# A change to a kernel

A Trainium2 kernel in Tile for eight cores. Each change is traced through the code before it is run; then its result is given, and at the end why.

## The inputs

From the reference program:

~~~python
kernel_name = 'mk_seq_postln_d1_jaxref_r4_feef26'
_drawn_inputs = setup_float32
def setup_float32(seed: int=0):
    np.random.seed(seed)
    _w = jnp.asarray
    def _L0_attn_setup():
        import jax, jax.numpy as jnp
        import numpy as np
        B, N, C = (8, 1024, 256)
        key = jax.random.key(0)
        k1, k2, k3 = jax.random.split(key, 3)
        x = jax.random.normal(k1, (B, N, C), dtype=jnp.float32)
        w_qkv = jax.random.normal(k2, (3 * C, C), dtype=jnp.float32) * C ** (-0.5)
        w_conv1 = jax.random.normal(k3, (C,), dtype=jnp.float32) * C ** (-0.5)
        return {'x': x, 'w_qkv': w_qkv, 'w_conv1': w_conv1}
    _L0_attn_in = _L0_attn_setup()
    def _L0_ffn_setup():
        import jax, jax.numpy as jnp
        import numpy as np
        D = 256
        H = 192
        E = 8
        K = 2
        NS = 2
        ROUTE_SCALE = 1.0
        def _gated_mlp(x, w1, w2):
            h = x @ w1.T
            y, g = jnp.split(h, 2, axis=-1)
            return y * jax.nn.silu(g) @ w2.T
        key = jax.random.key(0)
        ks = jax.random.split(key, 6)
        s = 0.02
        return {'x': jax.random.normal(ks[0], (2, 256, D), jnp.float32), 'gate_w': jax.random.normal(ks[1], (E, D), jnp.float32) * s, 'W1': jax.random.normal(ks[2], (E, 2 * H, D), jnp.float32) * s, 'W2': jax.random.normal(ks[3], (E, D, H), jnp.float32) * s, 'Ws1': jax.random.normal(ks[4], (2 * NS * H, D), jnp.float32) * s, 'Ws2': jax.random.normal(ks[5], (D, NS * H), jnp.float32) * s}
    _L0_ffn_in = _L0_ffn_setup()
    _d = {'L0_attn_x': _L0_attn_in['x'], 'L0_attn_w_qkv': _L0_attn_in['w_qkv'], 'L0_attn_w_conv1': _L0_attn_in['w_conv1'], 'L0_ffn_gate_w': _L0_ffn_in['gate_w'], 'L0_ffn_W1': _L0_ffn_in['W1'], 'L0_ffn_W2': _L0_ffn_in['W2'], 'L0_ffn_Ws1': _L0_ffn_in['Ws1'], 'L0_ffn_Ws2': _L0_ffn_in['Ws2']}
    _x0 = _d['L0_attn_x']
    _d['L0_attn_x'] = jax.random.normal(jax.random.fold_in(jax.random.key(0), 1), (2, 2048, 256), dtype=_x0.dtype)
    del _x0
    return _d
def setup_float32(seed=0):
    import zlib
    import numpy as np
    out = dict(_drawn_inputs(seed))
    spreads = {}
    factors = {'L0_ffn_gate_w': 8.0,
     'L0_ffn_W1': 8.0,
     'L0_ffn_W2': 8.0,
     'L0_ffn_Ws1': 2.875,
     'L0_ffn_Ws2': 2.794}
    for name, (base, spread) in spreads.items():
        noise = np.random.default_rng([zlib.crc32(name.encode()), seed]).standard_normal(out[name].shape)
        drawn = base * np.exp(spread * noise) if base else spread * noise
        out[name] = jnp.asarray(drawn.astype(out[name].dtype))
    for name, factor in factors.items():
        out[name] = (out[name] * factor).astype(out[name].dtype)
    return out
def setup_inputs():
    return {k: jnp.asarray(v).astype(jnp.bfloat16) for k, v in setup_float32(0).items()}
~~~

## The kernel

This version passes the check below.

~~~python
import ml_dtypes
import numpy as np
import concourse.tile as tile
from concourse import mybir
import concourse.bass as bass
import concourse.bass_isa as bass_isa
from concourse.replica_groups import get_cc_xor_peer_info
F32 = mybir.dt.float32
BF = mybir.dt.bfloat16
AF = mybir.ActivationFunctionType
ALU = mybir.AluOpType
AX = mybir.AxisListType
def input_shard_spec():
    return {
        "L0_attn_x": ("core_a", ("core_b", "hbm"), None),
        "L0_ffn_W1": (("core_a", "core_b"), None, "hbm"),
        "L0_ffn_W2": (("core_a", "core_b"), "hbm", None),
    }
def kernel(tc, ins, outs):
    nc = tc.nc
    x = ins["L0_attn_x"][:, :, :]
    wqkv = ins["L0_attn_w_qkv"][:, :]
    wc1 = ins["L0_attn_w_conv1"][:]
    gw = ins["L0_ffn_gate_w"]
    W1 = ins["L0_ffn_W1"]
    W2 = ins["L0_ffn_W2"]
    Ws1 = ins["L0_ffn_Ws1"][:, :]
    Ws2 = ins["L0_ffn_Ws2"][:, :]
    out = outs[0][:, :, :]
    NB = -1.0e30
    EPS = 1e-5
    tblnp = np.zeros((8, 128, 16), np.float32)
    for c in range(8):
        for q in range(8):
            own = (q // 4) == (c // 4)
            tblnp[c, :, q] = 0.0 if own else NB
            tblnp[c, :, 8 + q] = 1.0 if own else 0.0
    tbl_d = nc.inline_tensor(tblnp, name="own_sel_table")
    id_d = nc.inline_tensor(np.eye(128).astype(ml_dtypes.bfloat16), name="own_ident")
    from contextlib import ExitStack
    es = ExitStack()
    with es:
        cst = es.enter_context(tc.tile_pool(name="cst", bufs=1))
        wkl = es.enter_context(tc.tile_pool(name="wkl", bufs=12))
        dr = es.enter_context(tc.tile_pool(name="dr", bufs=1, space=bass.MemoryType.DRAM))
        wk = es.enter_context(tc.tile_pool(name="wk", bufs=4))
        pbig = es.enter_context(tc.tile_pool(name="pbig", bufs=4, space=bass.MemoryType.PSUM))
        pz = es.enter_context(tc.tile_pool(name="pz", bufs=1, space=bass.MemoryType.PSUM))
        psm = es.enter_context(tc.tile_pool(name="psm", bufs=2, space=bass.MemoryType.PSUM))
        ident = cst.tile([128, 128], BF, name="ident")
        cw = cst.tile([128, 2], BF, name="cw")
        x_sb = cst.tile([128, 4, 256], BF, name="x_sb")
        wq = cst.tile([128, 6, 256], BF, name="wq")
        wqv = wqkv.rearrange("(k p) d -> p k d", p=128)
        xv = x.flatten().rearrange("(p i d) -> p i d", p=128, i=4)
        nc.sync.dma_start(out=wq[:, 0:2, :], in_=wqkv[0:256, :].rearrange("(p k) d -> p k d", k=2))
        nc.scalar.dma_start(out=cw[:], in_=wc1.rearrange("(p k) -> p k", k=2))
        nc.sync.dma_start(out=x_sb[:, 0:2, :], in_=xv[:, 0:2, :])
        nc.sync.dma_start(out=x_sb[:, 2:4, :], in_=xv[:, 2:4, :])
        nc.sync.dma_start(out=ident[:], in_=id_d[:, :])
        nc.sync.dma_start(out=wq[:, 2:4, :], in_=wqv[:, 2:4, :])
        ws1n = cst.tile([128, 2, 768], BF, name="ws1n")
        w1n = cst.tile([128, 2, 384], BF, name="w1n")
        for e in range(2):
            nc.sync.dma_start(out=w1n[64 * e:64 * e + 64, :, :], in_=W1[e, :, :].rearrange("(s p j) d -> p s (j d)", s=2, p=64))
        nc.sync.dma_start(out=ws1n[:], in_=Ws1.rearrange("(s p j) d -> p s (j d)", s=2, p=128))
        spid = nc.sync.partition_id()
        tbl = cst.tile([128, 16], F32, name="tbl")
        nc.sync.dma_start(out=tbl[:], in_=tbl_d[:, :, :][bass.ds(spid, 1), :, :].rearrange("o r f -> (o r) f"))
        nc.sync.dma_start(out=wq[:, 4:6, :], in_=wqv[:, 4:6, :])
        gwn = cst.tile([128, 256], BF, name="gwn")
        nc.vector.memset(gwn[:], 0.0)
        nc.sync.dma_start(out=gwn[0:8, :], in_=gw[:, :])
        w2n = cst.tile([128, 2, 192], BF, name="w2n")
        ws2n = cst.tile([128, 2, 384], BF, name="ws2n")
        nc.scalar.preload_act_table_set("natural_log_exp_and_others")
        recv1 = cst.tile([128, 8, 2], F32, name="recv1")
        w1all = cst.tile([128, 8, 768], BF, name="w1all")
        w2all = cst.tile([128, 8, 384], BF, name="w2all")
        recvm = cst.tile([128, 8, 1], F32, name="recvm")
        recva = cst.tile([128, 8, 3], F32, name="recva")
        every = [cst.tile([128, 8, 256], BF, name="every%d" % i) for i in range(4)]
        cc = es.enter_context(tc.collective(
            replica_groups=[list(range(8))],
            shared_outs=[recv1[:], recvm[:], recva[:], w1all[:], w2all[:]] + [e[:] for e in every], sems=10))
        ET = mybir.EngineType
        es.enter_context(tc.manual_schedule(engines={ET.PE, ET.Activation, ET.DVE, ET.Pool}))
        ones = cst.tile([128, 512], BF, name="ones")
        nc.vector.memset(ones[:], 1.0)
        wd = cst.tile([128, 4, 128], BF, name="wd")
        nc.vector.memset(wd[:], 0.0)
        nhalf = cst.tile([128, 1], F32, name="nhalf")
        nc.vector.memset(nhalf[:], -0.5)
        om = cst.tile([128, 128], BF, name="om")
        nc.vector.memset(om[:], -1.0 / 256.0)
        dum = cst.tile([128, 1], F32, name="dum")
        nc.gpsimd.partition_all_reduce(dum[:], nhalf[:], 128, bass_isa.ReduceOp.max)
        warm = pz.tile([128, 512], F32, name="z1")
        for n in (512, 512, 512, 256):
            nc.tensor.matmul(warm[:, 0:n], lhsT=ones[:, 0:128], rhs=ones[:, 0:n], start=True, stop=True)
        def evac(dst, src, eng):
            if eng == "v":
                nc.vector.tensor_copy(dst, src)
            else:
                nc.scalar.copy(dst, src)
        def transposes(dst, blocks, eng):
            n = len(blocks)
            pt = pbig.tile([128, n, 128], BF, name="big")
            for i, b in enumerate(blocks):
                nc.tensor.transpose(pt[:, i, :b.shape[0]], b, ident[:b.shape[0], :b.shape[0]])
            evac(dst, pt[:], eng)
        xT = cst.tile([128, 2, 512], BF, name="xT")
        xcT = cst.tile([128, 2, 512], BF, name="xcT")
        wkT = cst.tile([128, 2, 2, 128], BF, name="wkT")
        wvT = cst.tile([128, 2, 2, 128], BF, name="wvT")
        gwT = cst.tile([128, 2, 8], BF, name="gwT")
        gwf = cst.tile([128, 2, 8], F32, name="gwf")
        gwc = cst.tile([128, 2, 2, 8], BF, name="gwc")
        ws1T = cst.tile([128, 2, 768], BF, name="ws1T")
        ws2T = cst.tile([128, 2, 384], BF, name="ws2T")
        w1m = cst.tile([128, 768], BF, name="w1m")
        w2m = cst.tile([128, 384], BF, name="w2m")
        def w1b(p, k, j, s):
            c = (3 * s + j) * 128
            return ws1T[:, k, c:c + 128] if p == 4 else w1all[:, 2 * p + k, c:c + 128]
        def w2b(p, j):
            c = 128 * j
            return ws2T[:, :, c:c + 128] if p == 4 else w2all[:, 2 * p:2 * p + 2, c:c + 128]
        yq = cst.tile([128, 15, 512], BF, name="yq")
        cy = cst.tile([128, 12], F32, name="cy")
        xs = cst.tile([128, 2, 512], BF, name="xs")
        order = [4, 0, 1, 2, 3]
        def u_wk(eng):
            transposes(wkT[:].rearrange("p a b c -> p (a b) c"),
                       [wq[:, 2 + kc, 128 * kd:128 * kd + 128] for kd in range(2) for kc in range(2)], eng)
        def u_ws1(s, eng):
            pt = pbig.tile([128, 2, 384], BF, name="big")
            for kd in range(2):
                for j in range(3):
                    nc.tensor.transpose(pt[:, kd, 128 * j:128 * j + 128], ws1n[:, s, 256 * j + 128 * kd:256 * j + 128 * kd + 128], ident[:])
            evac(ws1T[:, :, 384 * s:384 * s + 384], pt[:], eng)
        def u_ws2(eng):
            transposes(ws2T[:].rearrange("p k (j d) -> p (k j) d", j=3),
                       [ws2n[:, kd, :].rearrange("p (q j) -> p q j", j=3)[:, :, j] for kd in range(2) for j in range(3)], eng)
        def u_w1(s, eng):
            transposes(w1m[:, 384 * s:384 * s + 384].rearrange("p (b q) -> p b q", q=128),
                       [w1n[:, s, 128 * j:128 * j + 128] for j in range(3)], eng)
        def u_w2(eng):
            transposes(w2m[:].rearrange("p (j d) -> p j d", j=3),
                       [w2n[:].rearrange("p e (q j) -> p e q j", j=3)[:, :, :, j] for j in range(3)], eng)
        LATE = {12, 13, 14}
        BIAS = {10, 11}
        ypt = {}
        def u_ym(n, ks=(0, 1)):
            p, j = order[n // 3], n % 3
            if 0 in ks:
                ypt[n] = pz.tile([128, 512], F32, name="z1") if n == 11 else pbig.tile([128, 512], F32, name="big")
            for k in ks:
                nc.tensor.matmul(ypt[n][:], lhsT=w1b(p, k, j, 0), rhs=(xs if n in LATE else xcT)[:, k, :], start=(k == 0), stop=(k == 1))
        def u_ye(n, eng):
            yp = ypt[n]
            if n in BIAS:
                nc.scalar.activation(yq[:, n, :], yp[:], AF.Identity, bias=cy[:, n:n + 1], scale=1.0)
            else:
                evac(yq[:, n, :], yp[:], eng)
        def u_y(n, eng):
            u_ym(n)
            u_ye(n, eng)
        st1 = cst.tile([128, 4, 6], F32, name="st1")
        mv1 = cst.tile([128, 4, 2], F32, name="mv1")
        vxe = cst.tile([128, 4], F32, name="vxe")
        def u_xst(i):
            nc.vector.bn_stats(st1[:, i, :], x_sb[:, i, :])
        def u_xagg():
            for i in range(4):
                nc.vector.bn_aggr(mv1[:, i, :], st1[:, i, :])
            nc.vector.tensor_scalar(vxe[:].unsqueeze(2), mv1[:, :, 1:2], EPS, None, op0=ALU.add)
        gps = []
        def u_gwt():
            gps.append(pbig.tile([128, 2, 128], BF, name="big"))
            for k in range(2):
                nc.tensor.transpose(gps[0][:, k, :], gwn[:, 128 * k:128 * k + 128], ident[:])
        def u_gw():
            nc.vector.tensor_copy(gwT[:], gps[0][:, :, 0:8])
        xgp = []
        def u_gwc1():
            gm_ps = psm.tile([128, 8], F32, name="sm")
            xgp.append(gm_ps)
            for k in range(2):
                nc.tensor.matmul(gm_ps[:], lhsT=om[:], rhs=gwT[:, k, :], start=(k == 0), stop=(k == 1))
        def u_gwc2():
            nc.vector.tensor_tensor(out=gwf[:], in0=gwT[:], in1=xgp[0][:].unsqueeze(1).to_broadcast([128, 2, 8]), op=ALU.add)
            nc.vector.tensor_copy(gwc[:, 0, :, :], gwf[:])
            nc.vector.tensor_tensor(out=gwc[:, 1, :, :], in0=gwf[:], in1=gwc[:, 0, :, :], op=ALU.subtract)
        def u_xg():
            xg_ps = pz.tile([128, 4, 8], F32, name="z0")
            xgp.append(xg_ps)
            for i in range(4):
                for n, (k, h) in enumerate(kh):
                    nc.tensor.matmul(xg_ps[:, i, :], lhsT=xT[:, k, 128 * i:128 * i + 128], rhs=gwc[:, h, k, :],
                                     start=(i == 0 and n == 0), stop=False, skip_group_check=True)
        nwsb = cst.tile([128, 2], BF, name="nwsb")
        wvp = []
        def u_wv1():
            pt = pbig.tile([128, 2, 2, 128], BF, name="big")
            wvp.append(pt)
            for kd in range(2):
                for kc in range(2):
                    nc.tensor.transpose(pt[:, kd, kc, :], wq[:, 4 + kc, 128 * kd:128 * kd + 128], ident[:])
        def u_wv2():
            nc.scalar.copy(wvT[:], wvp[0][:])
        def u_wvm():
            nw_ps = psm.tile([128, 2], F32, name="sm")
            for kd in range(2):
                for kc in range(2):
                    nc.tensor.matmul(nw_ps[:, kd:kd + 1], lhsT=wq[:, 4 + kc, 128 * kd:128 * kd + 128], rhs=om[:, 0:1], start=(kc == 0), stop=(kc == 1))
            wvp.append(nw_ps)
        def u_wvm2():
            nc.vector.tensor_copy(nwsb[:], wvp[1][:])
        def u_xT(k, eng):
            transposes(xT[:, k, :].rearrange("p (b c) -> p b c", c=128), [x_sb[:, i, 128 * k:128 * k + 128] for i in range(4)], eng)
        kh = [(k, h) for k in range(2) for h in range(2)]
        def split(dst, src, scale=None):
            if scale is None:
                nc.vector.tensor_copy(dst[:, :, 0:1], src.unsqueeze(2))
                nc.vector.tensor_tensor(out=dst[:, :, 1:2], in0=src.unsqueeze(2), in1=dst[:, :, 0:1], op=ALU.subtract)
            else:
                nc.vector.tensor_scalar(dst[:, :, 0:1], src.unsqueeze(2), scale, None, op0=ALU.mult)
                nc.vector.scalar_tensor_tensor(out=dst[:, :, 1:2], in0=src.unsqueeze(2), scalar=scale, in1=dst[:, :, 0:1],
                                               op0=ALU.mult, op1=ALU.subtract)
        ub = psm.tile([128, 256], F32, name="sm")
        for k in range(2):
            nc.tensor.matmul(ub[:], lhsT=cw[:, k:k + 1].to_broadcast([128, 128]), rhs=wq[:, k, :], start=(k == 0), stop=(k == 1))
        agent = cst.tile([128, 4], F32, name="agent")
        scr = cst.tile([128, 4, 256], F32, name="scr")
        for i in range(4):
            nc.vector.tensor_tensor_reduce(out=scr[:, i, :], in0=x_sb[:, i, :], in1=ub[:], scale=1.0 / 16.0, scalar=0.0,
                                           op0=ALU.mult, op1=ALU.add, accum_out=agent[:, i:i + 1])
        u_xT(0, "a")
        u_xT(1, "a")
        u_wk("a")
        agb = cst.tile([128, 4, 2], BF, name="agb")
        split(agb, agent[:])
        scol_ps = psm.tile([128, 2], F32, name="sm")
        for k in range(2):
            for h in range(2):
                for i in range(4):
                    nc.tensor.matmul(scol_ps[:, k:k + 1], lhsT=x_sb[:, i, 128 * k:128 * k + 128], rhs=agb[:, i, h:h + 1],
                                     start=(i == 0 and h == 0), stop=(i == 3 and h == 1))
        u_xst(0)
        scol = cst.tile([128, 2, 2], BF, name="scol")
        split(scol, scol_ps[:])
        mn_ps = pz.tile([128, 512], F32, name="z1")
        for k in range(2):
            nc.tensor.matmul(mn_ps[:], lhsT=om[:], rhs=xT[:, k, :], start=(k == 0), stop=(k == 1))
        klp = psm.tile([128, 2], F32, name="sm")
        for c in range(2):
            for n, (k, h) in enumerate(kh):
                nc.tensor.matmul(klp[:, c:c + 1], lhsT=wkT[:, k, c, :], rhs=scol[:, k, h:h + 1], start=(n == 0), stop=(n == 3))
        kl_sb = cst.tile([128, 2], F32, name="kl_sb")
        nc.vector.tensor_copy(kl_sb[:], klp[:])
        inc1 = cc.remote_dma_broadcast_einops(recv1[:], kl_sb[:], remote_sem=cc.sems[0], repeat="R p f -> S p R f")
        cc.wait_inc(cc.sems[0], inc1, acquire=[recv1[:]])
        u_w1(0, "a")
        u_ws1(0, "a")
        u_wv1()
        u_wv2()
        u_w1(1, "a")
        def u_xc(k):
            nc.vector.tensor_tensor(out=xcT[:, k, :], in0=xT[:, k, :], in1=mn_ps[:], op=ALU.add)
        u_xc(0)
        def send_w1(g):
            sl = slice(384 * g, 384 * g + 384)
            incw = cc.remote_dma_broadcast_einops(w1all[:, :, sl], w1m[:, sl], remote_sem=cc.sems[(7, 9)[g]], repeat="R p f -> S p R f")
            cc.wait_inc(cc.sems[(7, 9)[g]], incw, acquire=[w1all[:, :, sl]])
        def send_w2():
            incw2 = cc.remote_dma_broadcast_einops(w2all[:], w2m[:], remote_sem=cc.sems[8], repeat="R p f -> S p R f")
            cc.wait_inc(cc.sems[8], incw2, acquire=[w2all[:]])
        send_w1(0)
        klw = cst.tile([128, 2, 8], F32, name="klw")
        nc.vector.tensor_tensor(out=klw[:], in0=recv1[:].rearrange("p r c -> p c r"),
                                in1=tbl[:, 8:16].unsqueeze(1).to_broadcast([128, 2, 8]), op=ALU.mult)
        klc = cst.tile([128, 2], F32, name="klc")
        nc.vector.tensor_reduce(out=klc[:].unsqueeze(2), in_=klw[:], axis=AX.X, op=ALU.add)
        km1 = cst.tile([128, 1], F32, name="km1")
        nc.vector.tensor_reduce(out=km1[:], in_=klc[:], axis=AX.X, op=ALU.max)
        nc.vector.memset(w2n[:, 0, 0:1], 0.0)
        nc.vector.memset(ws2n[:, 0, 0:1], 0.0)
        nc.sync.dma_start(out=w2n[:], in_=W2[:, :, :].rearrange("e p h -> p e h"))
        nc.sync.dma_start(out=ws2n[:], in_=Ws2.rearrange("(k p) h -> p k h", p=128))
        u_xc(1)
        kmx = cst.tile([128, 1], F32, name="kmx")
        nc.gpsimd.partition_all_reduce(kmx[:], km1[:], 128, bass_isa.ReduceOp.max)
        kld = cst.tile([128, 2], F32, name="kld")
        nc.vector.tensor_scalar(kld[:], klc[:], kmx[:], None, op0=ALU.subtract)
        kw = pz.tile([128, 512], F32, name="z0")
        nc.tensor.matmul(kw[:], lhsT=ones[:, 0:128], rhs=ones[:], start=True, stop=True)
        u_ym(0)
        ecol = cst.tile([128, 2], F32, name="ecol")
        nc.scalar.activation(ecol[:], kld[:], AF.Exp)
        ecb = cst.tile([128, 2, 2], BF, name="ecb")
        split(ecb, ecol[:])
        u_xst(1)
        u_gwt()
        u_ye(0, "a")
        u_gw()
        u_ym(1)
        b_ps = psm.tile([128, 3], F32, name="sm")
        for kd in range(2):
            for n, (k, h) in enumerate(kh):
                nc.tensor.matmul(b_ps[:, kd:kd + 1], lhsT=wq[:, 4 + k, 128 * kd:128 * kd + 128], rhs=ecb[:, k, h:h + 1], start=(n == 0), stop=(n == 3))
        for n, (k, h) in enumerate(kh):
            nc.tensor.matmul(b_ps[:, 2:3], lhsT=ones[:, 0:128], rhs=ecb[:, k, h:h + 1], start=(n == 0), stop=(n == 3))
        bb = cst.tile([128, 2, 2], BF, name="bb")
        split(bb, b_ps[:, 0:2])
        rin = cst.tile([128, 1], F32, name="rin")
        nc.vector.reciprocal(rin[:], b_ps[:, 2:3])
        u_xst(2)
        u_ye(1, "a")
        u_ws1(1, "a")
        l_ps = psm.tile([128, 4], F32, name="sm")
        for i in range(4):
            for n, (k, h) in enumerate(kh):
                nc.tensor.matmul(l_ps[:, i:i + 1], lhsT=xT[:, k, 128 * i:128 * i + 128], rhs=bb[:, k, h:h + 1], start=(n == 0), stop=(n == 3))
        lm = cst.tile([128, 1], F32, name="lm")
        nc.vector.tensor_reduce(out=lm[:], in_=l_ps[:], axis=AX.X, op=ALU.max)
        u_xst(3)
        gm = cst.tile([128, 1], F32, name="gm")
        nc.gpsimd.partition_all_reduce(gm[:], lm[:], 128, bass_isa.ReduceOp.max)
        nlm = cst.tile([128, 1], F32, name="nlm")
        nc.vector.tensor_scalar(nlm[:], gm[:], rin[:], -1.0, op0=ALU.mult, op1=ALU.mult)
        u_gwc1()
        u_gwc2()
        u_ym(2)
        u_ym(3)
        u_ym(4)
        u_ym(5)
        u_ye(2, "a")
        pf = cst.tile([128, 4], F32, name="pf")
        nc.scalar.activation(pf[:], l_ps[:], AF.Exp, bias=nlm[:], scale=rin[:])
        pc = cst.tile([128, 4, 2], BF, name="pc")
        split(pc, pf[:])
        u_xagg()
        incm = cc.remote_dma_broadcast_einops(recvm[:], nlm[:], remote_sem=cc.sems[1], repeat="R p f -> S p R f")
        cc.wait_inc(cc.sems[1], incm, acquire=[recvm[:]])
        u_ye(3, "a")
        u_ye(4, "a")
        u_w2("a")
        u_ye(5, "a")
        yps = psm.tile([128, 3, 2], F32, name="sm")
        for k in range(2):
            for i in range(4):
                nc.tensor.matmul(yps[:, k, :], lhsT=x_sb[:, i, 128 * k:128 * k + 128], rhs=pc[:, i, :], start=(i == 0), stop=(i == 3))
        for i in range(4):
            nc.tensor.matmul(yps[:, 2, :], lhsT=ones[:, 0:128], rhs=pc[:, i, :], start=(i == 0), stop=(i == 3))
        avs = cst.tile([128, 3], F32, name="avs")
        nc.vector.tensor_reduce(out=avs[:].unsqueeze(2), in_=yps[:], axis=AX.X, op=ALU.add)
        inca = cc.remote_dma_broadcast_einops(recva[:], avs[:], remote_sem=cc.sems[2], repeat="R p f -> S p R f")
        cc.wait_inc(cc.sems[2], inca, acquire=[recva[:]])
        send_w1(1)
        send_w2()
        mm = cst.tile([128, 8], F32, name="mm")
        nc.vector.scalar_tensor_tensor(out=mm[:], in0=recvm[:].rearrange("p r o -> p (r o)"), scalar=-1.0, in1=tbl[:, 0:8], op0=ALU.mult, op1=ALU.add)
        nM = cst.tile([128, 1], F32, name="nM")
        nc.vector.tensor_reduce(out=nM[:], in_=mm[:], axis=AX.X, op=ALU.max, negate=True)
        wall = cst.tile([128, 8], F32, name="wall")
        nc.scalar.activation(wall[:], mm[:], AF.Exp, bias=nM[:], scale=1.0)
        u_ws2("v")
        u_wvm()
        u_y(6, "a")
        u_xg()
        u_y(7, "a")
        ycw = cst.tile([128, 3, 8], F32, name="ycw")
        nc.vector.tensor_tensor(out=ycw[:], in0=recva[:].rearrange("p r c -> p c r"),
                                in1=wall[:].unsqueeze(1).to_broadcast([128, 3, 8]), op=ALU.mult)
        yc = cst.tile([128, 3], F32, name="yc")
        nc.vector.tensor_reduce(out=yc[:].unsqueeze(2), in_=ycw[:], axis=AX.X, op=ALU.add)
        u_wvm2()
        yb = cst.tile([128, 2, 2], BF, name="yb")
        split(yb, yc[:, 0:2])
        ac_ps = psm.tile([128, 2], F32, name="sm")
        for c in range(2):
            for n, (k, h) in enumerate(kh):
                nc.tensor.matmul(ac_ps[:, c:c + 1], lhsT=wvT[:, k, c, :], rhs=yb[:, k, h:h + 1], start=(n == 0), stop=False)
            for k in range(2):
                nc.tensor.matmul(ac_ps[:, c:c + 1], lhsT=nwsb[:, k:k + 1].to_broadcast([128, 128]), rhs=yb[:, k, 0:1], start=False, stop=(k == 1))
        avcb = cst.tile([128, 2, 2], BF, name="avcb")
        rtot = cst.tile([128, 1], F32, name="rtot")
        nc.vector.reciprocal(rtot[:], yc[:, 2:3])
        split(avcb, ac_ps[:], rtot[:])
        avcol = cst.tile([128, 2], F32, name="avcol")
        nc.vector.tensor_scalar(avcol[:], ac_ps[:], rtot[:], None, op0=ALU.mult)
        u_y(8, "a")
        q_ps = psm.tile([128, 20], F32, name="sm")
        for i in range(4):
            for k in range(2):
                nc.tensor.matmul(q_ps[:, i:i + 1], lhsT=xT[:, k, 128 * i:128 * i + 128], rhs=avcb[:, k, 0:1], start=(k == 0), stop=(k == 1))
        for k in range(2):
            nc.tensor.matmul(q_ps[:, 4:5], lhsT=avcb[:, k, 0:1].to_broadcast([128, 128]), rhs=avcb[:, k, 0:1], start=(k == 0), stop=(k == 1))
        var = cst.tile([128, 4], F32, name="var")
        nc.vector.scalar_tensor_tensor(out=var[:], in0=q_ps[:, 0:4], scalar=2.0 / 256.0, in1=vxe[:], op0=ALU.mult, op1=ALU.add)
        mva = cst.tile([128, 1], F32, name="mva")
        nc.vector.tensor_scalar(mva[:], q_ps[:, 4:5], 1.0 / 256.0, None, op0=ALU.mult)
        ev = cst.tile([128, 4], F32, name="ev")
        xga = xgp[1]
        for n, (k, h, g) in enumerate([(k, h, g) for k in range(2) for h, g in ((0, 0), (0, 1), (1, 0))]):
            nc.tensor.matmul(xga[:], lhsT=avcb[:, k, h:h + 1].to_broadcast([128, 128]),
                             rhs=gwc[:, g, k, :].unsqueeze(1).to_broadcast([128, 4, 8]), start=False, stop=(n == 5), skip_group_check=True)
        lnv = cst.tile([128, 4], F32, name="lnv")
        nc.scalar.activation(lnv[:], var[:], AF.Ln, bias=mva[:], scale=1.0)
        R = cst.tile([128, 4], F32, name="R")
        nc.scalar.activation(R[:], lnv[:], AF.Exp, scale=-0.5)
        m8 = cst.tile([128, 4, 8], F32, name="m8")
        df = cst.tile([128, 4, 8], F32, name="df")
        dfr = cst.tile([128, 4, 8], F32, name="dfr")
        msk = cst.tile([128, 4, 8], F32, name="msk")
        for i in range(4):
            nc.vector.max(out=m8[:, i, :], in_=xga[:, i, :])
        nc.vector.tensor_tensor(out=df[:], in0=xga[:], in1=m8[:, :, 0:1].to_broadcast([128, 4, 8]), op=ALU.subtract)
        u_ym(9)
        for n in range(12):
            p, j = order[n // 3], n % 3
            for k in range(2):
                nc.tensor.matmul(q_ps[:, 5 + n:6 + n], lhsT=w1b(p, k, j, 0), rhs=avcb[:, k, 0:1], start=(k == 0), stop=(k == 1))
        dg = cst.tile([128, 4, 128], BF, name="dg")
        nc.scalar.activation(dg[:, 1, :], ident[:], AF.Copy, scale=R[:, 1:2])
        nc.vector.tensor_scalar(dg[:, 0, :], ident[:], R[:, 0:1], None, op0=ALU.mult)
        nc.vector.tensor_tensor(out=dfr[:], in0=df[:], in1=R[:].unsqueeze(2).to_broadcast([128, 4, 8]), op=ALU.mult)
        ex = cst.tile([128, 4, 8], F32, name="ex")
        u_ye(9, "a")
        nc.scalar.activation(ex[:], dfr[:], AF.Exp)
        nc.scalar.preload_act_table_set("silu_and_others")
        for i in range(2, 4):
            nc.vector.tensor_scalar(dg[:, i, :], ident[:], R[:, i:i + 1], None, op0=ALU.mult)
        sme = cst.tile([128, 4], F32, name="sme")
        Wball = cst.tile([128, 5, 512], BF, name="Wball")
        x1T = cst.tile([128, 2, 512], BF, name="x1T")
        def rbm(pool, name, h):
            rb = pool.tile([128, 256], F32, name=name)
            nc.tensor.matmul(rb[:], lhsT=ones[:, 0:128], rhs=dg[:, 2 * h:2 * h + 2, :].rearrange("p i t -> p (i t)"), start=True, stop=True)
            return rb
        def f_x1(k, h, rb):
            sl = slice(256 * h, 256 * h + 256)
            nc.vector.scalar_tensor_tensor(out=x1T[:, k, sl], in0=xcT[:, k, sl], scalar=avcol[:, k:k + 1], in1=rb[:],
                                           op0=ALU.add, op1=ALU.mult)
        u_ym(10, (0,))
        rb0 = rbm(psm, "sm", 0)
        nc.vector.tensor_copy(cy[:], q_ps[:, 5:17])
        f_x1(0, 0, rb0)
        nc.vector.tensor_reduce(out=sme[:], in_=ex[:], axis=AX.X, op=ALU.add)
        f_x1(1, 0, rb0)
        rb1 = rbm(psm, "sm", 1)
        u_ym(10, (1,))
        u_ym(11)
        FULL = {7, 8} | BIAS | LATE
        A, B, C = (0, 256, (0, 1)), (256, 128, (2,)), (384, 128, (3,))
        def zt(i):
            return zb[0][:, i, :] if i < 2 else zb[i - 1][:]
        s_t = {}
        a_t = {}
        def f_gm(P, ns):
            t0, T, _ = P
            L = len(ns)
            gp = pbig.tile([128, L, T], F32, name="big")
            for m, n in enumerate(ns):
                p, j = order[n // 3], n % 3
                for k in range(2):
                    nc.tensor.matmul(gp[:, m, :], lhsT=w1b(p, k, j, 1), rhs=x1T[:, k, t0:t0 + T], start=(k == 0), stop=(k == 1))
            return gp
        def f_gs(P, ns, gp):
            t0, T, _ = P
            L = len(ns)
            s = wkl.tile([128, 512], BF, name="s")
            s = s[:, :L * T].rearrange("p (l t) -> p l t", l=L)
            nc.scalar.activation(s, gp[:], AF.Silu)
            s_t[P, ns] = s
        def f_g(P, ns):
            f_gs(P, ns, f_gm(P, ns))
        t_t = {}
        def f_m(P, ns):
            t0, T, _ = P
            L = len(ns)
            s = s_t[P, ns]
            t1 = wkl.tile([128, 512], BF, name="t1")
            t1 = t1[:, :L * T].rearrange("p (l t) -> p l t", l=L)
            done = [n in FULL or P is not A for n in ns]
            if all(done):
                nc.vector.tensor_tensor(out=t1, in0=yq[:, ns[0]:ns[0] + L, t0:t0 + T], in1=s, op=ALU.mult)
            else:
                for m, n in enumerate(ns):
                    if done[m]:
                        nc.vector.tensor_tensor(out=t1[:, m, :], in0=yq[:, n, t0:t0 + T], in1=s[:, m, :], op=ALU.mult)
                    else:
                        nc.vector.scalar_tensor_tensor(out=t1[:, m, :], in0=yq[:, n, t0:t0 + T], scalar=cy[:, n:n + 1], in1=s[:, m, :],
                                                       op0=ALU.add, op1=ALU.mult)
            t_t[P, ns] = t1
            if ns[0] < 3:
                a_t[P, ns] = t1
        def f_w(P, ns, eng):
            t0, T, _ = P
            L = len(ns)
            a = wk.tile([128, 512], BF, name="a")
            a = a[:, :L * T].rearrange("p (l t) -> p l t", l=L)
            w0, w1 = ns[0] // 3, ns[-1] // 3
            wb = Wball[:, w0:w1 + 1, t0:t0 + T]
            if w0 == w1 and L > 1:
                wb = wb.to_broadcast([128, L, T])
            e = nc.gpsimd if eng == "p" else nc.vector
            e.tensor_tensor(out=a, in0=t_t[P, ns], in1=wb, op=ALU.mult)
            a_t[P, ns] = a
        def f_z(P, ns):
            a = a_t[P, ns]
            for m, n in enumerate(ns):
                p, j = order[n // 3], n % 3
                for c, i in enumerate(P[2]):
                    nc.tensor.matmul(zt(i).rearrange("p (k d) -> p k d", k=2), lhsT=a[:, m, 128 * c:128 * c + 128], rhs=w2b(p, j),
                                     start=False, stop=(n == 14), skip_group_check=True)
        def f_res(P):
            for c, i in enumerate(P[2]):
                for k in range(2):
                    nc.tensor.matmul(zt(i)[:, 128 * k:128 * k + 128], lhsT=xs[:, k, 128 * i:128 * i + 128], rhs=ident[:],
                                     start=(c == 0 and k == 0), stop=False, skip_group_check=True)
        rse = cst.tile([128, 4], F32, name="rse")
        wm = cst.tile([128, 4, 8], F32, name="wm")
        wt = cst.tile([8, 512], BF, name="wt")
        wt_d = dr.tile([2, 2048], BF, name="wt_d")
        def gate1():
            nc.vector.reciprocal(rse[:], sme[:])
            nc.vector.tensor_tensor(out=msk[:], in0=xga[:], in1=m8[:, :, 1:2].to_broadcast([128, 4, 8]), op=ALU.is_ge)
            nc.vector.tensor_tensor(out=wm[:], in0=ex[:], in1=rse[:].unsqueeze(2).to_broadcast([128, 4, 8]), op=ALU.mult)
            nc.vector.tensor_tensor(out=wd[:, :, 0:8], in0=wm[:], in1=msk[:], op=ALU.mult)
        def gate2():
            wt_ps = psm.tile([128, 512], BF, name="sm")
            for i in range(4):
                nc.tensor.transpose(wt_ps[:, 128 * i:128 * i + 128], wd[:, i, :], ident[:])
            nc.scalar.copy(wt[:], wt_ps[0:8, :])
            nc.sync.dma_start(out=wt_d[:, :].rearrange("h (p t) -> p h t", p=4), in_=wt[:])
            for p in (0, 2):
                for h in range(2):
                    nc.sync.dma_start(out=Wball[64 * h:64 * h + 64, 1 + p:3 + p, :].rearrange("q p t -> q (p t)"),
                                      in_=wt_d[h:h + 1, 512 * p:512 * p + 1024].to_broadcast([64, 1024]))
        t_st = cst.tile([128, 4, 6], F32, name="st2")
        mv2 = cst.tile([128, 4, 2], F32, name="mv2")
        ve2 = cst.tile([128, 4], F32, name="ve2")
        lv2 = cst.tile([128, 4], F32, name="lv2")
        r2 = cst.tile([128, 4], F32, name="r2")
        nmr = cst.tile([128, 4], F32, name="nmr")
        mine = [cst.tile([128, 256], BF, name="mine%d" % i) for i in range(4)]
        zc = cst.tile([128, 256], F32, name="zc")
        outv = out.rearrange("b n d -> (b n d)").rearrange("(r p i d) -> p r i d", r=8, p=128, i=4)
        def ln_stats(P):
            for i in P[2]:
                nc.vector.bn_stats(t_st[:, i, :], zt(i))
            for i in P[2]:
                nc.vector.bn_aggr(mv2[:, i, :], t_st[:, i, :])
        def ln_pow(P):
            sl = slice(P[2][0], P[2][-1] + 1)
            L = len(P[2])
            if P is not A:
                nc.scalar.activation(lv2[:, sl], mv2[:, sl, 1], AF.Ln, bias=ev[:, sl], scale=1.0)
                nc.scalar.activation(r2[:, sl], lv2[:, sl], AF.Exp, scale=-0.5)
                return
            nc.vector.tensor_tensor(out=ve2[:, sl].unsqueeze(2), in0=mv2[:, sl, 1:2], in1=ev[:, sl].unsqueeze(2), op=ALU.add)
            nc.gpsimd.tensor_tensor(out=r2[:, sl], in0=ve2[:, sl], in1=nhalf[:].to_broadcast([128, L]), op=ALU.pow)
        def ln_nmr(P):
            sl = slice(P[2][0], P[2][-1] + 1)
            nc.vector.scalar_tensor_tensor(out=nmr[:, sl].unsqueeze(2), in0=mv2[:, sl, 0:1], scalar=-1.0, in1=r2[:, sl].unsqueeze(2), op0=ALU.mult, op1=ALU.mult)
        def ln_out(i, eng):
            if i == 3:
                nc.vector.tensor_scalar(zc[:], zt(i), mv2[:, i, 0:1], None, op0=ALU.subtract)
                nc.vector.tensor_scalar(mine[i][:], zc[:], r2[:, i:i + 1], None, op0=ALU.mult)
            elif eng == "v":
                nc.vector.tensor_scalar(mine[i][:], zt(i), mv2[:, i, 0:1], r2[:, i:i + 1], op0=ALU.subtract, op1=ALU.mult)
            else:
                nc.scalar.activation(mine[i][:], zt(i), AF.Identity, bias=nmr[:, i:i + 1], scale=r2[:, i:i + 1])
        def ln_send(n0):
            sem = cc.sems[3 + n0]
            for arm in tc.SwitchCoreId([ET.Pool], n=128):
                me = arm.logical % 8
                base = arm.logical - me
                to = get_cc_xor_peer_info(arm.logical, me, node_id_4=arm.node_id_4)
                if me:
                    cc.remote_dma(every[n0][:, me, :], mine[n0][:], remote_sem=sem, pid=to.peer_pid,
                                  routing_id=to.peer_routing_id, dma_engine_mask=to.peer_dma_mask)
                else:
                    n = 0
                    for r in range(1, 8):
                        frm = get_cc_xor_peer_info(base + r, r, node_id_4=arm.node_id_4)
                        n += bin(frm.peer_dma_mask).count("1")
                    cc.wait_inc(sem, n, acquire=[every[n0][:]])
            with tc.If(spid == 0):
                nc.sync.dma_start(out=outv[:, 0, n0, :], in_=mine[n0][:])
                nc.sync.dma_start(out=outv[:, 1:8, n0, :], in_=every[n0][:, 1:8, :])
        def yadd(n, eng):
            e = nc.gpsimd if eng == "p" else nc.vector
            sl = slice(0 if n in FULL else 256, 512)
            e.tensor_scalar(yq[:, n, sl], yq[:, n, sl], cy[:, n:n + 1], None, op0=ALU.add)
        G = [(A, (0, 1)), (A, (2,)), (B, (0, 1, 2)), (C, (0, 1, 2))]
        G += [(A, (n, n + 1)) for n in range(3, 15, 2)]
        G += [(P, (n, n + 1, n + 2)) for P in (B, C) for n in range(3, 15, 3)]
        ENG = "    vvvpvv" + "vpvv" + "vvvv"
        g = lambda *q: [f_g(*G[i]) for i in q]
        m = lambda *q: [f_m(*G[i]) for i in q]
        w = lambda *q: [f_w(*G[i], ENG[i]) for i in q]
        z = lambda *q: [f_z(*G[i]) for i in q]
        yadd(7, "p")
        yadd(8, "p")
        for n in (0, 1, 2):
            yadd(n, "p")
        g(1)
        gate1()
        nc.vector.tensor_scalar(ev[:], var[:], mva[:], EPS, op0=ALU.add, op1=ALU.mult)
        zb = {0: pz.tile([128, 2, 256], F32, name="z0")}
        g0 = f_gm(*G[0])
        gate2()
        f_gs(*G[0], g0)
        g(4)
        u_ye(10, "a")
        g(5)
        u_ye(11, "a")
        m(1)
        for k in range(2):
            nc.vector.tensor_scalar(xs[:, k, :], xcT[:, k, :], avcol[:, k:k + 1], None, op0=ALU.add)
        f_res(A)
        m(0)
        g(6)
        zb[1] = pz.tile([128, 256], F32, name="z1")
        m(4)
        g(7)
        z(1, 0)
        u_y(12, "a")
        m(5)
        g(8)
        f_x1(0, 1, rb1)
        f_x1(1, 1, rb1)
        u_y(13, "a")
        m(6)
        g(9)
        m(7)
        w(4)
        u_y(14, "a")
        g(2)
        m(8)
        w(5)
        f_res(B)
        z(4)
        w(6, 7)
        m(9)
        g(3)
        z(5)
        m(2)
        w(8)
        zb[2] = psm.tile([128, 256], F32, name="sm")
        f_res(C)
        g(10)
        z(6)
        w(9)
        m(3)
        for n in (3, 4, 5):
            yadd(n, "v")
        g(14)
        z(7)
        m(10)
        g(11)
        z(2, 8)
        w(10)
        m(14)
        for n in (6, 9):
            yadd(n, "v")
        g(15)
        z(9)
        w(14)
        m(11)
        w(11)
        g(12)
        m(15)
        w(15)
        z(3, 10)
        ln_stats(A)
        ln_pow(A)
        m(12)
        w(12)
        g(16)
        z(11)
        ln_nmr(A)
        g(13)
        m(16)
        ln_out(0, "a")
        w(16)
        z(14)
        g(17)
        m(13)
        ln_out(1, "a")
        w(13)
        ln_send(0)
        ln_send(1)
        z(12)
        nc.scalar.preload_act_table_set("natural_log_exp_and_others")
        m(17)
        w(17)
        z(13, 15)
        ln_stats(B)
        ln_pow(B)
        z(16, 17)
        ln_nmr(B)
        ln_out(2, "a")
        ln_send(2)
        ln_stats(C)
        ln_pow(C)
        ln_out(3, "v")
        ln_send(3)
~~~

## The check

Each version is built for the chip and then run in the instruction-level simulator with its race detector on. The run must end, and the outputs must be finite and agree with the reference within bounds. A version can fail by a data race, a semaphore race, a deadlock, NaN or inf, wrong values, a read of memory that it has not written, or a refusal by the build. The simulator fills memory that was never written with NaN and refuses most reads of bytes that still belong to an earlier tile. Tile gives a tile its slot at its first write; tiles of one tag take their slots in the order in which the code first writes them, while other ready work may be reordered; a deadlock over slots is found when the kernel is built.

## Change 1, to the kernel above

~~~diff
--- before.py
+++ after.py
@@ -82,7 +82,7 @@
         every = [cst.tile([128, 8, 256], BF, name="every%d" % i) for i in range(4)]
         cc = es.enter_context(tc.collective(
             replica_groups=[list(range(8))],
-            shared_outs=[recv1[:], recvm[:], recva[:], w1all[:], w2all[:]] + [e[:] for e in every], sems=10))
+            shared_outs=[recv1[:], recvm[:], recva[:], w1all[:], w2all[:]] + [e[:] for e in every], sems=11))
         ET = mybir.EngineType
         es.enter_context(tc.manual_schedule(engines={ET.PE, ET.Activation, ET.DVE, ET.Pool}))
         ones = cst.tile([128, 512], BF, name="ones")
@@ -573,6 +573,7 @@
                 nc.vector.tensor_scalar(mine[i][:], zt(i), mv2[:, i, 0:1], r2[:, i:i + 1], op0=ALU.subtract, op1=ALU.mult)
             else:
                 nc.scalar.activation(mine[i][:], zt(i), AF.Identity, bias=nmr[:, i:i + 1], scale=r2[:, i:i + 1])
+        sent = {}
         def ln_send(n0):
             sem = cc.sems[3 + n0]
             for arm in tc.SwitchCoreId([ET.Pool], n=128):
@@ -581,7 +582,10 @@
                 to = get_cc_xor_peer_info(arm.logical, me, node_id_4=arm.node_id_4)
                 if me:
                     cc.remote_dma(every[n0][:, me, :], mine[n0][:], remote_sem=sem, pid=to.peer_pid,
-                                  routing_id=to.peer_routing_id, dma_engine_mask=to.peer_dma_mask)
+                                  routing_id=to.peer_routing_id, dma_engine_mask=to.peer_dma_mask, local_sem=cc.sems[10])
+                    sent[me] = sent.get(me, 0) + bin(to.peer_dma_mask).count("1")
+                    if n0 == 3:
+                        cc.wait_inc(cc.sems[10], sent[me], acquire_for_writing=[t[:] for t in mine], block_collective=True)
                 else:
                     n = 0
                     for r in range(1, 8):
~~~

### Trace

1. The hunks.
- Hunk 1: `sems=10` becomes `sems=11`. This adds index 10 to `cc.sems` and changes no buffer.
- Hunk 2: a Python dict `sent = {}` is made once, outside `ln_send`.
- Hunk 3: `cc.remote_dma(...)` gains `local_sem=cc.sems[10]`. `sent[me]` then grows by the bit count of `to.peer_dma_mask`. At `n0 == 3` a `cc.wait_inc(cc.sems[10], sent[me], acquire_for_writing=..., block_collective=True)` is issued on Pool, naming the four `mine` tiles. No PSUM bank, tag or shape changes.

2. Is index 10 free? Uses before the change are `sems[0]` (recv1), `[1]` (recvm), `[2]` (recva), `[3 + n0]` = 3 to 6 (`every`), `(7, 9)[g]` (w1) and `[8]` (w2). That is ten, 0 to 9. Index 10 is new, within 11, and no other copy names it. The Trainium skill's overview gives 256 semaphores on the core, of which some are reserved, so one more is likely no space question. Closed.

3. Is SBUF touched by a new access? The wait names `mine[0..3]`, `[128, 256]` BF each. They are written by `ln_out(0..3)`, all traced before `ln_send(3)`, and read by the remote copies. Nothing writes `mine` after `ln_send(3)`, the last line of the kernel. The acquisition therefore adds no writer that could race, and no first read of unwritten bytes. Closed.

4. What does the wait ask for? `me = arm.logical % 8` and `base = arm.logical - me`, inside `for arm in tc.SwitchCoreId([ET.Pool], n=128)`. The Python body runs once for each arm, at build time, whereas a core executes only its own arm. The `% 8` and the nonzero `base` fit logical ids 0 to 127, hence sixteen arms for each value of `me`.

5. The build loop by hand for `me = 1`, with c the bit count of `peer_dma_mask`, taken equal across these arms for the arithmetic.
- `ln_send(0)`: arm 1 sets `sent[1] = c`. Arm 9 makes it 2c. A middle arm, 65, makes it 9c. Arm 121 makes it 16c.
- `ln_send(1)` ends at 32c and `ln_send(2)` at 48c.
- `ln_send(3)`: arm 1 makes it 49c and emits its wait with 49c. Arm 9 emits 50c, and arm 121 emits 64c.
`sent` is never emptied and is keyed by `me`, not by `arm.logical`, so nothing separates the arms.

6. What does core 1 deliver? It runs arm 1 in each of four calls, so it issues four `cc.remote_dma` with `local_sem=cc.sems[10]`. If one copy adds c, as the receiving count `n += bin(frm.peer_dma_mask).count("1")` treats its remote semaphore, the total is 4c. The wait wants 49c. If one copy added a fixed 16 instead, the total would be 64, and 49c would still exceed it for c of 2 or more. No later instruction increments `sems[10]`.

7. Could another core fill the gap? `local_sem` belongs to the sender. The remote writes name `remote_sem=sem`, indices 3 to 6. Core 0 takes the `else` branch, with no send and no wait on `sems[10]`. Cores 2 to 7 accumulate their own keys in the same way, so seven cores wait for about twelve times what they receive.

8. Does the count survive if masks differ between arms? With unequal masks the sum is over 49 terms, against the core's four. Every mask that moves data has at least one bit, so the excess is at least 45. Only a switch yielding one arm per `me` would make the count 4c; `n=128` and the use of `base` speak against it. The body of `SwitchCoreId` is not printed.

9. Does the ordinary result flow come first? The earlier `ln_send(0..2)` emit no new wait. In `ln_send(3)` the sends precede the wait in the arm, so core 0 can receive everything and write `out`. The seven sending cores still cannot finish their Pool streams, since GpSimd is a strict FIFO by the Trainium skill's TensorE page. The run does not end.

10. Is it a semaphore race instead? Only one wait per core uses `sems[10]`, after all its increments are issued, and nothing clears it between them. An unmet threshold is not an ambiguous one. Wrong values and NaN have no source, since arithmetic is unchanged.

11. Forecast: one fault stands, the build-time accumulation of `sent[me]` over the arms of all groups of eight. It makes the last Pool wait on cores 1 to 7 unsatisfiable on every schedule, so the version should hang. The residual doubt is how many arms the switch yields.

Verdict before the run: it deadlocks (chance of passing: 14 in 100).

### Result

The version deadlocked.

~~~text
concourse.bass_interp.DeadlockException: Deadlock detected!
 Core 3 deadlocked waiting for Sem97 (barrier_Pool_Activation_PE_DVE_SP_release), sem=0 is_ge 1 in instruction I-3343
 Core 3 deadlocked waiting for Sem107 (collective_6_88), sem=0 is_ge 80 in instruction I-5681
~~~

## Trying a fix

Steps 5 and 6 found it: `sent[me]` sums other cores' arms. Core 3 is likely held at the Pool wait, in no printed line; sem=0 against 80 is then likely the padded `every` slot behind it. The repair must count one arm's four copies.

~~~diff
--- before.py
+++ after.py
@@ -584,5 +584,5 @@
                     cc.remote_dma(every[n0][:, me, :], mine[n0][:], remote_sem=sem, pid=to.peer_pid,
                                   routing_id=to.peer_routing_id, dma_engine_mask=to.peer_dma_mask, local_sem=cc.sems[10])
-                    sent[me] = sent.get(me, 0) + bin(to.peer_dma_mask).count("1")
+                    sent[me] = (n0 + 1) * bin(to.peer_dma_mask).count("1")
                     if n0 == 3:
                         cc.wait_inc(cc.sems[10], sent[me], acquire_for_writing=[t[:] for t in mine], block_collective=True)
~~~

Each arm now overwrites `sent[me]` from its own mask just before the wait reads it, so at `n0 == 3` the count is four copies' worth whatever arms the switch yields. Padding at the join can then follow. The remaining risk is that a copy raises `local_sem` by something other than the mask's bit count, or that the printed 80 belongs to another fault. A pass is the likelier result. Chance of passing: 80 in 100.

The patched version passed the check.

The patched version passed, so the count of one arm's four copies is reached; it was not run on a chip. The patch cures the fault and keeps the change whole. That core 3 stood at the Pool wait, and that the 80 is the padded `every` slot, were guesses at left-out lines, which the pass does not settle.

## Why change 1 failed

The code and the patched run decide it: the body of the `SwitchCoreId` loop is traced for every arm, while a core runs one arm. That `block_collective=True` makes the wait execute on Pool comes from the tools. Before the change no wait on `sems[10]` stood in Pool's way, and nothing rewrites `mine` after its send. On a chip the same unreachable wait would hang (not run).

The trace in hindsight. Step 5 decided it: `sent` "is keyed by `me`, not by `arm.logical`". The runs settle the doubt of steps 8 and 11: more than one arm per `me` was summed, since with one arm the sum at `n0 == 3` would equal the count of the patched version, which passed.

Step 7's "about twelve times what they receive" is 49c against 4c under step 5's equal masks and sixteen arms; the runs neither confirm nor refute it, because the 80 is not known to be a count on `sems[10]`. Step 7 is false in giving core 0 "no wait on `sems[10]`": the join pads every arm up to the largest announced count, and the end of the kernel waits for it on core 0 too. For the same reason step 6 is false in "No later instruction increments `sems[10]`", though the padding comes after the Pool wait and cannot release it. Step 10 is false in "Only one wait per core uses `sems[10]`": announced counts are also waited for at kernel end.

Steps 4 and 5 rested on the unprinted `SwitchCoreId`. No step foresaw sem=0.

To carry over. When a wait's count is accumulated in a Python variable inside a per-core switch, separate what all traced arms add from what the one executed arm increments. For a wait on a `local_sem`, compute the count from that arm's own sends.
